# A change to a kernel

A Trainium2 kernel in raw Bass. Each change is traced through the code before it is run; then its result is given, and at the end why.

## The inputs

From the reference program:

~~~python
kernel_name = 'mk_gnn_resnorm_d2_gnn_r32_dc1c50'
~~~

The reference program's inputs, by name, type and shape:

~~~text
x: float32 [3125, 64]
src: int32 [103125]
dst: int32 [103125]
edge_type_32: int32 [103125]
L0_gnn_W: float32 [64, 64]
L0_gnn_b: float32 [64]
L1_gnn_basis: float32 [30, 64, 64]
L1_gnn_coeff: float32 [32, 30]
L1_gnn_self_weight: float32 [64, 64]
L1_gnn_bias: float32 [64]
~~~

## The kernel

This version passes the check below.

~~~python
from contextlib import ExitStack
from types import SimpleNamespace
import concourse.bass as bass
from concourse import mybir
N, D, E, R, B = 3125, 64, 103125, 32, 30
LO, HI = 125, 25
P = 128
J = 4
GE = J * P
NG = -(-E // GE)
C = -(-NG // P)
GP = C * P
NPAIR = NG // 2
NQUAD = NG // 4
ONE = LO
W = 18
KW = W * HI
ND = N + 19
Q2 = 2
KW2 = Q2 * LO
ROUND = 12582912.0
FAR = -1048576.0
EPS = 1e-5
TOPVAL = 1024.0
TINY = 1e-30
EXACT = 2048.0
DEG, HOP1, HOP2 = range(3)
HALVES = ((0, HI // 2 + 1), (HI // 2 + 1, HI))
RW = (R + 1) * D
KEYS, LOS, KEY2, ROWS = range(4)
def build(nc, x, src, dst, typ, w, b, basis, coeff, selfw, bias, out):
    fp32, i32 = mybir.dt.float32, mybir.dt.int32
    fp16 = mybir.dt.float16
    ALU, ACT, AX = mybir.AluOpType, mybir.ActivationFunctionType, mybir.AxisListType
    ctx = ExitStack()
    with ctx:
        def sb(name, shape, dt):
            return ctx.enter_context(nc.sbuf_tensor(name, shape, dt))
        def sem(name):
            return ctx.enter_context(nc.semaphore(name))
        rel_dram = nc.dram_tensor("rel_dram", (R, D, D), fp32, kind="Internal").ap()
        count_dram = nc.dram_tensor("count_dram", (HI, N), fp16, kind="Internal").ap()
        deg_dram = nc.dram_tensor("deg_dram", (N,), fp32, kind="Internal").ap()
        feature_dram = nc.dram_tensor("feature_dram", (N, D), fp32, kind="Internal").ap()
        table = nc.dram_tensor("table", (N * R, D), fp32, kind="Internal").ap()
        adj = sb("adj", [P, HI, ND], fp16)
        adj_flat = adj[:, :, :].rearrange("p h n -> p (h n)")
        def inside(first_hi, words, dt=fp32):
            start = first_hi * ND
            return adj_flat[:, start:start + 2 * words].bitcast(dt)
        TM = C * GE
        TAIL = 12
        def tm(n, dt=fp32):
            start = 18 * ND + n * 2 * TM
            return adj_flat[:, start:start + 2 * TM].bitcast(dt)
        raw = [tm(n, i32) for n in range(3)]
        srcF, typF, keyF, key2F, hiF, dstF = (tm(n) for n in range(3, 9))
        eid = adj_flat[:, 18 * ND + 9 * 2 * TM:18 * ND + 9 * 2 * TM + 2 * GE].bitcast(fp32)
        LISTS = 18 * ND + 3 * 2 * TM
        zero_first = adj_flat[:, 0:TAIL * ND].bitcast(fp32)
        zero_weights = adj_flat[:, TAIL * ND:18 * ND].bitcast(fp32)
        zero_raw = adj_flat[:, 18 * ND:LISTS].bitcast(fp32)
        zero_rest = adj_flat[:, LISTS + 4 * 2 * TM:HI * ND].bitcast(fp32)
        zero_lists = [adj_flat[:, LISTS + k * 4 * TM:LISTS + (k + 1) * 4 * TM].bitcast(fp32) for k in range(2)]
        basis_sb = inside(12, D * D)
        rel_sb = inside(15, D * D)
        oh2 = inside(0, 2 * J * KW2).rearrange("p (s j k) -> p s j k", s=2, j=J)
        got = inside(13, 4 * J * D).rearrange("p (s j d) -> p s j d", s=4, j=J)
        acc = inside(4, (HI + Q2) * D)
        y = inside(7, HI * D).rearrange("p (h d) -> p h d", h=HI)
        iota_2 = inside(9, KW2)
        y2 = inside(10, HI * D).rearrange("p (h d) -> p h d", h=HI)
        sources = inside(12, J * GP).rearrange("p (j g) -> p j g", j=J)
        key2_kept = inside(15, J * GP).rearrange("p (j g) -> p j g", j=J)
        columns_kept = inside(17, GP, i32)[32:33, :]
        ones = inside(18, HI * D).rearrange("p (h d) -> p h d", h=HI)
        u0 = sb("u0", [P, 2 * RW], fp16)
        split1 = u0[:, 0:HI * 2 * D].rearrange("p (h d) -> p h d", h=HI)
        xT = u0[0:D, 0:2 * J * P * 2].bitcast(fp32).rearrange("p (s n) -> p s n", s=2)
        rel16 = u0[:, :].rearrange("p (k n) -> p k n", k=2)
        u1 = sb("u1", [P, 4 * J * GP], fp16)
        split2 = u1[:, 0:HI * 2 * D].rearrange("p (h d) -> p h d", h=HI)
        keys = u1[:, 0:2 * J * GP].bitcast(fp32).rearrange("p (j g) -> p j g", j=J)
        los = u1[:, 2 * J * GP:4 * J * GP].bitcast(fp32).rearrange("p (j g) -> p j g", j=J)
        head = sb("head", [P, 2 * D + B + R], fp32)
        bvec, biasvec = head[:, 0:D], head[:, D:2 * D]
        wt, wsb = head[0:D, 0:D], head[0:D, D:2 * D]
        cfsb, cft = head[0:R, 2 * D:2 * D + B], head[0:B, 2 * D + B:]
        key2 = sb("key2", [P, J, GP], fp32)
        rows = sb("rows", [P, J, GP], fp32)
        prop = sb("prop", [P, HI, D], fp32)
        xs = sb("xs", [P, HI, D], fp32)
        u2 = sb("u2", [P, 2 * J * KW + 4 * J * P], fp16)
        relF = u2[:, 0:2 * RW].bitcast(fp32)
        ohk = u2[:, 0:2 * J * KW].rearrange("p (s j k) -> p s j k", s=2, j=J)
        ohl = u2[:, 2 * J * KW:].rearrange("p (s j k) -> p s j k", s=4, j=J)
        stage = u2[:, 0:4 * 2 * 512].bitcast(fp32).rearrange("p (s n) -> p s n", s=4)
        iota_k = sb("iota_k", [P, KW], fp16)
        ident = sb("ident", [P, P], fp32)
        sm = sb("sm", [P, 6], fp32)
        sm2 = sb("sm2", [P, 6], fp32)
        tabl = sb("tabl", [D, GP], i32)
        bases, columns = tabl[0:1, :], tabl[32:33, :]
        cnts = sb("cnts", [1, 2], fp32)
        passes = sb("passes", [1, 3], i32)
        dinv = sb("dinv", [P, HI], fp32)
        dinv2 = sb("dinv2", [P, HI], fp32)
        rind = sb("rind", [P, HI], fp32)
        divisor = sb("divisor", [P, HI], fp32)
        deg = sb("deg", [P, HI], fp32)
        u3 = sb("u3", [P, 7 * D], fp32)
        tmp = u3[:, 0:3 * D].rearrange("p (n d) -> p n d", n=3)
        x1 = u3[:, 3 * D:5 * D].rearrange("p (s d) -> p s d", s=2)
        x16 = u3[:, 5 * D:7 * D].bitcast(fp16).rearrange("p (s k d) -> p s k d", s=2, k=2)
        away4 = u0[:, 0:4 * J * LO].rearrange("p (s j k) -> p s j k", s=4, j=J)
        x1T = u2[:, 4 * 2 * 512:4 * 2 * 512 + 2 * P].rearrange("p (s n) -> p s n", s=2)
        ident16 = sb("ident16", [P, P], fp16)
        onesrow = u3[0:1, 3 * D:3 * D + P]
        top = sb("top", [P, 2], fp32)
        one_top = sb("one_top", [1, 4], fp32)
        scales = sb("scales", [P, 4], fp32)
        dinv_s = sb("dinv_s", [P, HI], fp32)
        stats = sb("stats", [P, 6], fp32)
        mv = sb("mv", [P, 4], fp32)
        rstd = sb("rstd", [P, 2], fp32)
        idx = sb("idx", [P, 4, J], i32)
        count_part = split1[:, :, 0:HI]
        degp = u2[:, 0:2 * HI].bitcast(fp32)
        degh = u2[0:HI, 2 * HI:2 * HI + 2 * LO].bitcast(fp32)
        mean = inside(6, 2 * HI)[:, 0:HI]
        var = inside(6, 2 * HI)[:, HI:]
        epsv = sb("epsv", [P, 1], fp32)
        ps = ctx.enter_context(nc.psum_tensor("ps", [P, 8, 512], fp32))
        ps16 = ps[:, 2, 0:P].bitcast(fp16)
        s_src, s_dst, s_typ = sem("s_src"), sem("s_dst"), sem("s_typ")
        s_pad = sem("s_pad")
        s_x, s_small, s_basis, s_self, s_rel, s_relw, s_bias = (sem(n) for n in ("s_x", "s_small", "s_basis", "s_self", "s_rel", "s_relw", "s_bias"))
        s_c0, s_ident, s_const, s_eid = (sem(n) for n in ("s_c0", "s_ident", "s_const", "s_eid"))
        s_head, s_wt, s_relps, s_relsb, s_xT, s_xTs, s_xw, s_xws = (sem(n) for n in ("s_head", "s_wt", "s_relps", "s_relsb", "s_xT", "s_xTs", "s_xw", "s_xws"))
        d_step = sem("d_step")
        s_keysF, s_keyT, s_keysb, s_rowT, s_rows, s_zero = (sem(n) for n in ("s_keysF", "s_keyT", "s_keysb", "s_rowT", "s_rows", "s_zero"))
        key_ready, win_done, win_free = (sem(n) for n in ("key_ready", "win_done", "win_free"))
        s_deg, s_prop, s_hop, s_hopfree, s_split2, s_var, s_std = (sem(n) for n in ("s_deg", "s_prop", "s_hop", "s_hopfree", "s_split2", "s_var", "s_std"))
        s_x1, s_x1ps, s_x1T, s_y, s_ysb, s_selfps, s_selfsb = (sem(n) for n in ("s_x1", "s_x1ps", "s_x1T", "s_y", "s_ysb", "s_selfps", "s_selfsb"))
        s_yout = [sem(f"s_yout{i}") for i in range(4)]
        s_adjfree, s_many, s_manyT, s_flag = (sem(n) for n in ("s_adjfree", "s_many", "s_manyT", "s_flag"))
        def sum_signals(name):
            one = SimpleNamespace()
            one.made, one.stored, one.iota, one.acc, one.step = (sem(f"{name}_{n}") for n in ("made", "stored", "iota", "acc", "step"))
            one.idx_ready, one.taken, one.oh_ready = (sem(f"{name}_{n}") for n in ("idx_ready", "taken", "oh_ready"))
            one.done, one.free, one.cleared = (sem(f"{name}_{n}") for n in ("done", "free", "cleared"))
            one.got = [sem(f"{name}_got{i}") for i in range(4)]
            return one
        MSG = sum_signals("msg")
        EDGE = [sum_signals(n) for n in ("deg", "hop1", "hop2")]
        s_cnt, s_degp, lo_ready, s_away, s_lo1 = (sem(n) for n in ("s_cnt", "s_degp", "lo_ready", "s_away", "s_lo1"))
        s_id16, s_rel16, s_top, s_topT, s_onetop, s_scale = (sem(n) for n in ("s_id16", "s_rel16", "s_top", "s_topT", "s_onetop", "s_scale"))
        s_fd, s_fv, s_fs, s_fin, s_out = sem("s_fd"), sem("s_fv"), sem("s_fs"), sem("s_fin"), sem("s_out")
        block = ctx.enter_context(nc.Block())
        FULL = E // GE
        TOP = FULL - P
        LAST = E - FULL * GE
        @block.sync
        def _(sp):
            sp.wait_ge(s_pad, 3)
            for a, r, s in ((dst, raw[1], s_dst), (src, raw[0], s_src), (typ, raw[2], s_typ)):
                v = r.rearrange("p (c e) -> p c e", c=C)
                sp.dma_start(v[:, 0, :], a[0:P * GE].rearrange("(p e) -> p e", p=P)).then_inc(s, 16)
                sp.dma_start(v[0:TOP, 1, :], a[P * GE:FULL * GE].rearrange("(p e) -> p e", e=GE)).then_inc(s, 16)
                sp.dma_start(v[TOP:TOP + 1, 1, 0:LAST], a[FULL * GE:E].rearrange("(p e) -> p e", p=1)).then_inc(s, 16)
            sp.wait_ge(s_relsb, 8)
            sp.dma_start(rel_dram.rearrange("r i o -> r (i o)"), rel_sb[0:R, :]).then_inc(s_relw, 16)
            sp.wait_ge(s_relw, 16)
            sp.wait_ge(s_xw, 7)
            sp.dma_start(bvec, b[None, :].to_broadcast([P, D])).then_inc(s_bias, 16)
            sp.dma_start(biasvec, bias[None, :].to_broadcast([P, D])).then_inc(s_bias, 16)
            sp.wait_ge(s_prop, 1)
            sp.dma_start(count_dram[None, :, :], adj[ONE:ONE + 1, :, 0:N]).then_inc(s_cnt, 16)
            sp.wait_ge(s_cnt, 16)
            sp.dma_start(count_part[0:LO], count_dram.rearrange("h (p m) -> p h m", p=LO)).then_inc(s_cnt, 16)
            sp.wait_ge(s_degp, 1)
            sp.dma_start(deg_dram.rearrange("(p m) -> p m", p=LO), degp[0:LO, :]).then_inc(s_cnt, 16)
            sp.wait_ge(s_cnt, 48)
            sp.dma_start(degh, deg_dram.rearrange("(h l) -> h l", l=LO)).then_inc(s_cnt, 16)
            sp.wait_ge(s_deg, 1)
            for half in (relF[0:D], relF[D:2 * D]):
                sp.dma_start(half[:, 0:R * D].rearrange("i (r o) -> i r o", r=R), rel_dram.rearrange("r i o -> i r o")).then_inc(s_rel, 16)
                sp.dma_start(half[:, R * D:(R + 1) * D], selfw).then_inc(s_rel, 16)
            sp.wait_ge(s_flag, 1)
            many = sp.value_load(passes[0:1, 2:3], min_val=0, max_val=1)
            for k, features in ((DEG, ones), (HOP1, prop), (HOP2, prop)):
                with sp.If(many != 0):
                    sp.wait_ge(EDGE[k].made, 1)
                    sp.dma_start(feature_dram.rearrange("(h l) d -> l h d", l=LO), features[0:LO, :, :]).then_inc(EDGE[k].stored, 16)
                    sp.wait_ge(EDGE[k].stored, 16)
            tv = table.rearrange("(n r) d -> n (r d)", r=R)
            for q in range(HI):
                for c in range(4):
                    sp.wait_ge(s_ysb, 4 * q + c + 1)
                    sp.dma_start(tv[q * LO:(q + 1) * LO, c * 512:(c + 1) * 512], stage[0:LO, c, :]).then_inc(s_yout[c], 16)
            for k, h in enumerate(HALVES):
                sp.wait_ge(s_fin, k + 1)
                sp.dma_start(out.rearrange("(h l) d -> l h d", l=LO)[:, h[0]:h[1], :], y[0:LO, h[0]:h[1], :]).then_inc(s_out, 16)
            sp.wait_ge(s_out, 32)
        @block.gpsimd
        def _(pool):
            pool.memset(raw[0], 0).then_inc(s_pad, 1)
            pool.memset(raw[1], N - 1).then_inc(s_pad, 1)
            pool.memset(raw[2], 0).then_inc(s_pad, 1)
            pool.memset(ident[:], 0.0).then_inc(s_c0, 1)
            pool.wait_ge(s_c0, 1)
            pool.affine_select(out=ident[:], in_=ident[:], compare_op=ALU.not_equal, fill=1.0, base=0,
                               pattern=[[-1, P]], channel_multiplier=1).then_inc(s_ident, 1)
            pool.iota(eid, [[1, GE]], base=P * GE - E, channel_multiplier=GE,
                      allow_small_or_imprecise_dtypes=True).then_inc(s_eid, 1)
            pool.iota(iota_k[:], [[1, KW]], base=0, channel_multiplier=0, allow_small_or_imprecise_dtypes=True).then_inc(s_const, 1)
            pool.memset(onesrow, 1.0).then_inc(s_c0, 1)
            pool.memset(ohl, 0.0).then_inc(s_c0, 1)
            pool.wait_ge(s_c0, 3)
            pool.memset(ohl[:, :, :, ONE:ONE + 1], 1.0).then_inc(s_lo1, 1)
            pool.memset(epsv[:], EPS).then_inc(s_const, 1)
            pool.memset(zero_first, 0.0).then_inc(s_zero, 1)
            pool.wait_ge(s_relw, 16)
            pool.memset(zero_weights, 0.0).then_inc(s_zero, 1)
            pool.wait_ge(s_keysF, 3)
            pool.memset(zero_raw, 0.0).then_inc(s_zero, 1)
            pool.memset(zero_rest, 0.0).then_inc(s_zero, 1)
            pool.wait_ge(s_keyT, 4)
            pool.memset(zero_lists[0], 0.0).then_inc(s_zero, 1)
            def gather_all(S, rows_of):
                m2 = pool.value_load(passes[0:1, 1:2], min_val=1, max_val=N)
                with pool.Fori(0, m2) as v:
                    def gather(g, s):
                        pool.wait_ge(S.idx_ready, v * NG + g + 1)
                        pool.sem_inc(S.taken, 1)
                        for j in range(J):
                            pool.indirect_dma_start(got[:, s, j, :], None, rows_of,
                                                    bass.IndirectOffsetOnAxis(ap=idx[:, s, j:j + 1], axis=0)).then_inc(S.got[s], 16)
                    with pool.Fori(0, NQUAD) as i:
                        for s in range(4):
                            gather(i * 4 + s, s)
                    for s in range(2):
                        gather(NQUAD * 4 + s, s)
            pool.wait_ge(s_flag, 1)
            many = pool.value_load(passes[0:1, 2:3], min_val=0, max_val=1)
            for S in EDGE:
                with pool.If(many != 0):
                    pool.wait_ge(S.made, 1)
                    pool.iota(iota_2, [[1, KW2]], base=0, channel_multiplier=0, allow_small_or_imprecise_dtypes=True).then_inc(S.iota, 1)
                    pool.wait_ge(S.stored, 16)
                    gather_all(S, feature_dram)
            for c in range(4):
                pool.wait_ge(s_yout[c], 16 * HI)
            pool.iota(iota_2, [[1, KW2]], base=0, channel_multiplier=0, allow_small_or_imprecise_dtypes=True).then_inc(MSG.iota, 1)
            gather_all(MSG, table)
        @block.scalar
        def _(act):
            act.dma_start(wsb, w).then_inc(s_small, 16)
            act.dma_start(cfsb, coeff).then_inc(s_small, 16)
            act.dma_start(xs[0:LO, :, :], x.rearrange("(h l) d -> l h d", l=LO)).then_inc(s_x, 16)
            act.dma_start(basis_sb[0:B, :], basis.rearrange("b i o -> b (i o)")).then_inc(s_basis, 16)
            act.wait_ge(s_head, 2)
            act.copy(wt, ps[0:D, 0, 0:D]).then_inc(s_wt, 1)
            act.copy(cft, ps[0:B, 1, 0:R]).then_inc(s_wt, 1)
            for k in range(8):
                act.wait_ge(s_relps, k + 1)
                act.copy(rel_sb[0:R, k * 512:(k + 1) * 512], ps[0:R, 2 + k % 2, :]).then_inc(s_relsb, 1)
            def x_copy(k):
                n = min(4, HI - 4 * k)
                act.wait_ge(s_xT, k + 1)
                if k >= 2:
                    act.wait_ge(s_xw, k - 1)
                act.copy(xT[:, k % 2, 0:n * LO], ps[0:D, k % 2, 0:n * LO]).then_inc(s_xTs, 1)
            for k in range(7):
                n = min(4, HI - 4 * k)
                if k == 0:
                    x_copy(0)
                if k < 6:
                    x_copy(k + 1)
                act.wait_ge(s_xw, k + 1)
                act.copy(prop[0:LO, 4 * k:4 * k + n, :], ps[0:LO, 6 + k % 2, 0:n * D].rearrange("p (n d) -> p n d", n=n)).then_inc(s_xws, 1)
            act.wait_ge(s_rows, 1)
            m1 = act.value_load(passes[0:1, 0:1], min_val=1, max_val=N)
            act.wait_ge(s_keysb, 4)
            act.wait_ge(s_const, 2)
            act.wait_ge(s_lo1, 1)
            act.sem_inc(lo_ready, 4)
            with act.Fori(0, m1) as v:
                def distance(g, s):
                    act.wait_ge(lo_ready, v * NG + g + 1)
                    for j in range(J):
                        last = act.activation(away4[:, s, j, :], iota_k[:, 0:LO], ACT.Abs, bias=los[:, j, bass.ds(g, 1)])
                    last.then_inc(s_away, 1)
                def one_hot(g, s):
                    act.wait_ge(s_away, v * NG + g + 1)
                    act.wait_ge(win_done, v * NG + g + 1)
                    act.activation(ohl[:, s, :, 0:LO], away4[:, s, :, :], ACT.Relu, scale=-1.0, bias=1.0).then_inc(lo_ready, 1)
                act.wait_ge(lo_ready, v * NG + 4)
                act.wait_ge(win_done, v * NG + 4)
                distance(0, 0)
                with act.Fori(0, NQUAD) as i:
                    for s in range(4):
                        distance(i * 4 + s + 1, (s + 1) % 4)
                        one_hot(i * 4 + s, s)
                distance(NG - 1, 1)
                one_hot(NG - 2, 0)
                one_hot(NG - 1, 1)
            def number_all(S, of):
                m2 = act.value_load(passes[0:1, 1:2], min_val=1, max_val=N)
                with act.Fori(0, m2) as v:
                    def number(g, s):
                        act.wait_ge(S.done, v * NG + g + 1)
                        act.copy(idx[:, s, :], of[:, :, bass.ds(g, 1)].rearrange("p j o -> p (j o)")).then_inc(S.idx_ready, 1)
                    act.wait_ge(S.done, v * NG + 4)
                    with act.Fori(0, NQUAD) as i:
                        for s in range(4):
                            number(i * 4 + s, s)
                    for s in range(2):
                        number(NQUAD * 4 + s, s)
            act.wait_ge(s_flag, 1)
            many = act.value_load(passes[0:1, 2:3], min_val=0, max_val=1)
            for k in (DEG, HOP1, HOP2):
                with act.If(many != 0):
                    act.wait_ge(EDGE[k].made, 1)
                    number_all(EDGE[k], sources)
                if k == DEG:
                    act.wait_ge(s_var, 1)
                    act.activation(dinv[:], deg[:], ACT.Sqrt).then_inc(s_std, 1)
            def deviation(q):
                act.wait_ge(s_var, q + 2)
                act.activation(rstd[0:LO, q % 2:q % 2 + 1], mv[0:LO, 2 * (q % 2) + 1:2 * (q % 2) + 2], ACT.Sqrt, bias=epsv[0:LO, :]).then_inc(s_std, 1)
            deviation(0)
            for q in range(HI):
                act.wait_ge(s_x1ps, q + 1)
                act.copy(x1T[:, q % 2, 0:LO], ps16[:, 0:LO]).then_inc(s_x1T, 1)
                if q < HI - 1:
                    deviation(q + 1)
                for c in range(4):
                    act.wait_ge(s_y, 4 * q + c + 1)
                    if q >= 1:
                        act.wait_ge(s_yout[c], 16 * q)
                    act.activation(stage[0:LO, c, :], ps[0:LO, 3 + c, :], ACT.Copy, scale=scales[0:LO, 3:4]).then_inc(s_ysb, 1)
            number_all(MSG, rows)
            def squares(k):
                h = HALVES[k]
                act.wait_ge(s_fv, k + 1)
                act.activation(y2[0:LO, h[0]:h[1], :], y[0:LO, h[0]:h[1], :], ACT.Square).then_inc(s_fs, 1)
            def deviations(k):
                g = var[0:LO, HALVES[k][0]:HALVES[k][1]]
                act.wait_ge(s_fv, 3 + k)
                act.activation(g, g, ACT.Sqrt, bias=epsv[0:LO, :], scale=1.0 / D).then_inc(s_fd, 1)
            squares(0)
            squares(1)
            deviations(0)
            deviations(1)
        @block.tensor
        def _(pe):
            pe.wait_ge(s_ident, 1)
            pe.wait_ge(s_small, 32)
            pe.transpose(ps[0:D, 0, 0:D], wsb, ident[0:D, 0:D]).then_inc(s_head, 1)
            pe.transpose(ps[0:B, 1, 0:R], cfsb, ident[0:R, 0:R]).then_inc(s_head, 1)
            pe.wait_ge(s_wt, 2)
            pe.wait_ge(s_basis, 16)
            for k in range(8):
                if k >= 2:
                    pe.wait_ge(s_relsb, k - 1)
                pe.matmul(ps[0:R, 2 + k % 2, :], cft, basis_sb[0:B, k * 512:(k + 1) * 512], start=True, stop=True).then_inc(s_relps, 1)
            pe.wait_ge(s_relsb, 8)
            def greatest(k):
                pe.wait_ge(s_top, k + 1)
                pe.transpose(ps[0:1, 2, 0:P], top[:, k:k + 1], ident[:]).then_inc(s_topT, 1)
                pe.wait_ge(s_onetop, k + 1)
                pe.matmul(ps[:, 2, 0:2], onesrow, one_top[0:1, 2 * k:2 * k + 2], start=True, stop=True).then_inc(s_topT, 1)
            pe.wait_ge(s_keysF, 1)
            for k in range(6):
                last = pe.transpose(ps[0:1, k // 4, (k % 4) * P:(k % 4 + 1) * P], sm[:, k:k + 1], ident[:])
            last.then_inc(s_rowT, 1)
            for k, (arr, need) in enumerate(((srcF, 2), (typF, 2), (keyF, 3), (key2F, 3))):
                pe.wait_ge(s_keysF, need)
                v = arr.rearrange("p (c j e) -> p c j e", c=C, j=J)
                for c in range(C):
                    t = 2 + (2 * k + c) % 4
                    if 2 * k + c >= 4 and c == 0:
                        pe.wait_ge(s_keysb, k - 1)
                    for j in range(J):
                        last = pe.transpose(ps[:, t, j * P:(j + 1) * P], v[:, c, j, :], ident[:])
                    last.then_inc(s_keyT, 1)
            pe.wait_ge(s_x, 16)
            def x_transpose(k):
                n = min(4, HI - 4 * k)
                if k >= 2:
                    pe.wait_ge(s_xTs, k - 1)
                for m in range(n):
                    last = pe.transpose(ps[0:D, k % 2, m * LO:(m + 1) * LO], xs[0:LO, 4 * k + m, :], ident[0:LO, 0:LO])
                last.then_inc(s_xT, 1)
            pe.wait_ge(s_rows, 1)
            x_transpose(0)
            for k in range(7):
                if k < 6:
                    x_transpose(k + 1)
                n = min(4, HI - 4 * k)
                pe.wait_ge(s_xTs, k + 1)
                if k >= 2:
                    pe.wait_ge(s_xws, k - 1)
                for m in range(n):
                    last = pe.matmul(ps[0:LO, 6 + k % 2, m * D:(m + 1) * D], xT[:, k % 2, m * LO:(m + 1) * LO], wt, start=True, stop=True)
                last.then_inc(s_xw, 1)
            pe.wait_ge(s_rows, 1)
            m1 = pe.value_load(passes[0:1, 0:1], min_val=1, max_val=N)
            pe.wait_ge(s_keysb, 4)
            pe.sem_inc(win_done, 4)
            with pe.Fori(0, m1) as v:
                def window(g, s):
                    o = s % 2
                    pe.wait_ge(lo_ready, v * NG + g + 5)
                    pe.wait_ge(key_ready, v * NG + g + 1)
                    pe.wait_ge(win_free, v * NG + g + 1)
                    for j in range(J):
                        last = pe.matmul(ps[:, o, 0:KW], ohl[:, s, j, :], ohk[:, o, j, :], start=(j == 0), stop=(j == J - 1))
                    last.then_inc(win_done, 1)
                with pe.Fori(0, NQUAD) as i:
                    for s in range(4):
                        window(i * 4 + s, s)
                for s in range(2):
                    window(NQUAD * 4 + s, s)
            def add_up_all(S):
                m2 = pe.value_load(passes[0:1, 1:2], min_val=1, max_val=N)
                pe.sem_inc(S.done, 4)
                with pe.Fori(0, m2) as v:
                    def add_up(g, s, nth):
                        o = s % 2
                        pe.wait_ge(S.oh_ready, v * NG + g + 1)
                        pe.wait_ge(S.free, v * NG + g + 1)
                        pe.wait_ge(S.got[s], nth * (16 * J))
                        for j in range(J):
                            for h in range(Q2):
                                last = pe.matmul(ps[0:LO, 2 * o + h, 0:D], oh2[:, o, j, h * LO:(h + 1) * LO], got[:, s, j, :],
                                                 start=(j == 0), stop=(j == J - 1))
                        last.then_inc(S.done, 1)
                    with pe.Fori(0, NQUAD) as i:
                        for s in range(4):
                            add_up(i * 4 + s, s, v * (NQUAD + (s < 2)) + i + 1)
                    for s in range(2):
                        add_up(NQUAD * 4 + s, s, v * (NQUAD + 1) + NQUAD + 1)
            greatest(0)
            pe.wait_ge(s_many, 1)
            pe.transpose(ps[0:1, 3, 0:P], top[:, 1:2], ident[:]).then_inc(s_manyT, 1)
            pe.wait_ge(s_scale, 1)
            pe.wait_ge(s_cnt, 64)
            pe.transpose(ps[0:LO, 2, 0:HI], degh, ident[0:HI, 0:HI]).then_inc(s_deg, 1)
            pe.wait_ge(s_flag, 1)
            many = pe.value_load(passes[0:1, 2:3], min_val=0, max_val=1)
            def edge_by_edge(k):
                with pe.If(many != 0):
                    pe.wait_ge(EDGE[k].made, 1)
                    add_up_all(EDGE[k])
                    pe.wait_ge(EDGE[k].cleared, 1)
            edge_by_edge(DEG)
            def hop(q, parts, n):
                if n >= 2:
                    pe.wait_ge(s_hopfree, n - 1)
                for h in range(HI):
                    last = pe.matmul(ps[0:LO, n % 2, 0:2 * D], adj[:, h, q * LO:(q + 1) * LO], parts[:, h, :], start=(h == 0), stop=(h == HI - 1))
                last.then_inc(s_hop, 1)
            pe.wait_ge(s_prop, 2)
            edge_by_edge(HOP1)
            for q in range(HI):
                hop(q, split1, q)
                if q == 4:
                    greatest(1)
            pe.wait_ge(s_split2, HI)
            edge_by_edge(HOP2)
            hop(0, split2, HI)
            hop(1, split2, HI + 1)
            for q in range(HI):
                if q == 0:
                    pe.wait_ge(s_rel16, 1)
                if q == 0:
                    pe.wait_ge(s_id16, 1)
                pe.wait_ge(s_x1, q + 1)
                pe.transpose(ps16[:, 0:LO], x16[0:LO, q % 2, :, :].rearrange("p t d -> p (t d)"), ident16[0:LO, 0:LO]).then_inc(s_x1ps, 1)
                if q < HI - 2:
                    hop(q + 2, split2, HI + q + 2)
                pe.wait_ge(s_x1T, q + 1)
                for c in range(4):
                    if q >= 1:
                        pe.wait_ge(s_ysb, 4 * (q - 1) + c + 1)
                    for k in range(2):
                        last = pe.matmul(ps[0:LO, 3 + c, :], x1T[:, q % 2, 0:LO], rel16[:, k, c * 512:(c + 1) * 512], start=(k == 0), stop=(k == 1))
                    last.then_inc(s_y, 1)
                if q >= 1:
                    pe.wait_ge(s_selfsb, q)
                for k in range(2):
                    last = pe.matmul(ps[0:LO, 7, 0:D], x1T[:, q % 2, 0:LO], rel16[:, k, R * D:RW], start=(k == 0), stop=(k == 1))
                last.then_inc(s_selfps, 1)
            pe.wait_ge(s_selfsb, HI)
            pe.wait_ge(s_ysb, 4 * HI)
            add_up_all(MSG)
        @block.vector
        def _(dve):
            steps = [0]
            def step(ins):
                steps[0] += 1
                ins.then_inc(d_step, 1)
                dve.wait_ge(d_step, steps[0])
            def chunked(a, c):
                return a.rearrange("p (c e) -> p c e", c=C)[:, c, :]
            dve.wait_ge(s_ident, 1)
            dve.tensor_copy(ident16[:], ident[:]).then_inc(s_id16, 1)
            dve.wait_ge(s_dst, 48)
            step(dve.tensor_copy(dstF, raw[1]))
            dve.tensor_reduce(sm[:, 0:2], dstF.rearrange("p (c e) -> p c e", c=C), axis=AX.X, op=ALU.min)
            step(dve.tensor_reduce(sm2[:, 0:2], dstF.rearrange("p (c e) -> p c e", c=C), axis=AX.X, op=ALU.max))
            step(dve.tensor_scalar(sm2[:, 2:4], sm[:, 0:2], 1.0 / LO, 0.5 / LO - 0.5, ALU.mult, ALU.add))
            step(dve.tensor_scalar(sm[:, 2:4], sm2[:, 2:4], ROUND, -ROUND, ALU.add, ALU.add))
            step(dve.tensor_scalar(sm2[:, 4:6], sm[:, 2:4], float(LO), None, ALU.mult))
            step(dve.tensor_tensor(sm2[:, 2:4], sm2[:, 0:2], sm[:, 0:2], ALU.subtract))
            step(dve.tensor_tensor(sm2[:, 0:2], sm2[:, 0:2], sm2[:, 4:6], ALU.subtract))
            step(dve.tensor_reduce(sm[:, 4:5], sm2[:, 2:4], axis=AX.X, op=ALU.max))
            dve.tensor_reduce(sm[:, 5:6], sm2[:, 0:2], axis=AX.X, op=ALU.max).then_inc(s_keysF, 1)
            dve.wait_ge(s_src, 48)
            step(dve.tensor_copy(srcF, raw[0]))
            step(dve.tensor_scalar(keyF, srcF, 1.0 / LO, 0.5 / LO - 0.5, ALU.mult, ALU.add))
            step(dve.tensor_scalar(hiF, keyF, ROUND, -ROUND, ALU.add, ALU.add))
            dve.wait_ge(s_typ, 48)
            step(dve.tensor_copy(typF, raw[2]))
            step(dve.scalar_tensor_tensor(typF, srcF, float(R), typF, ALU.mult, ALU.add))
            step(dve.scalar_tensor_tensor(srcF, hiF, float(LO), srcF, ALU.mult, ALU.subtract))
            dve.nop().then_inc(s_keysF, 1)
            for c in range(C):
                dve.tensor_scalar(chunked(key2F, c), chunked(dstF, c), sm2[:, 4 + c:5 + c], None, ALU.subtract)
                step(dve.tensor_scalar(chunked(keyF, c), chunked(dstF, c), sm[:, c:c + 1], None, ALU.subtract))
            dve.wait_ge(s_eid, 1)
            step(dve.scalar_tensor_tensor(keyF, keyF, float(HI), hiF, ALU.mult, ALU.add))
            step(dve.tensor_scalar(eid, eid, 0.0, FAR, ALU.is_ge, ALU.mult))
            dve.tensor_tensor(chunked(keyF, 1), chunked(keyF, 1), eid, ALU.add)
            step(dve.tensor_tensor(chunked(key2F, 1), chunked(key2F, 1), eid, ALU.add))
            dve.nop().then_inc(s_keysF, 1)
            dve.wait_ge(s_rowT, 1)
            dve.tensor_copy(bases, ps[0:1, 0, 0:GP])
            dve.tensor_scalar(columns, ps[0:1, 0, GP:2 * GP], float(D), None, ALU.mult)
            step(dve.tensor_reduce(cnts[:], ps[0:1, 1, 0:2 * P].rearrange("p (k n) -> p k n", k=2), axis=AX.X, op=ALU.max))
            dve.tensor_scalar(cnts[0:1, 0:1], cnts[0:1, 0:1], 1.0 / W, 0.5 / W - 0.5, ALU.mult, ALU.add)
            step(dve.tensor_scalar(cnts[0:1, 1:2], cnts[0:1, 1:2], 1.0 / KW2, 0.5 / KW2 - 0.5, ALU.mult, ALU.add))
            step(dve.tensor_scalar(cnts[:], cnts[:], ROUND, -ROUND, ALU.add, ALU.add))
            step(dve.tensor_scalar(passes[0:1, 0:2], cnts[:], 1.0, None, ALU.add))
            dve.nop().then_inc(s_rows, 1)
            for k, to in enumerate((los, rows, keys, key2)):
                for c in range(C):
                    dve.wait_ge(s_keyT, 2 * k + c + 1)
                    last = dve.tensor_copy(to[:, :, c * P:(c + 1) * P],
                                           ps[:, 2 + (2 * k + c) % 4, :].rearrange("p (j n) -> p j n", j=J))
                step(last)
                dve.nop().then_inc(s_keysb, 1)
            dve.memset(zero_lists[1], 0.0).then_inc(s_zero, 1)
            m1 = dve.value_load(passes[0:1, 0:1], min_val=1, max_val=N)
            dve.wait_ge(s_const, 2)
            dve.wait_ge(s_zero, 6)
            dve.sem_inc(win_free, 2)
            with dve.Fori(0, m1) as v:
                def one_hots(g, s):
                    for j in range(J):
                        last = dve.tensor_scalar(ohk[:, s, j, :], iota_k[:], keys[:, j, bass.ds(g, 1)], None, ALU.is_equal)
                    last.then_inc(key_ready, 1)
                def add_window(g, s, done):
                    base = dve.value_load(bases[0:1, bass.ds(g, 1)], min_val=0, max_val=N)
                    dve.wait_ge(win_done, done + 4)
                    dve.wait_ge(win_free, done + 1)
                    a = adj[:, :, bass.ds(base, W)]
                    dve.tensor_tensor(a, a, ps[:, s, 0:KW].rearrange("p (n h) -> p h n", h=HI), ALU.add).then_inc(win_free, 1)
                one_hots(0, 0)
                with dve.Fori(0, NPAIR - 1) as i:
                    g = i * 2
                    one_hots(g + 1, 1)
                    add_window(g, 0, v * NG + g + 1)
                    one_hots(g + 2, 0)
                    add_window(g + 1, 1, v * NG + g + 2)
                one_hots(NG - 1, 1)
                add_window(NG - 2, 0, v * NG + NG - 1)
                add_window(NG - 1, 1, v * NG + NG)
                dve.tensor_scalar(keys, keys, -float(KW), None, ALU.add).then_inc(s_adjfree, 1)
                dve.tensor_scalar(bases, bases, float(W), float(N), ALU.add, ALU.min).then_inc(s_adjfree, 1)
                dve.wait_ge(s_adjfree, v * 2 + 2)
            step(dve.memset(deg[:], 1.0))
            dve.nop().then_inc(s_prop, 1)
            def magnitude(k, of, want):
                step(dve.tensor_reduce(top[:, k:k + 1] if want == P else top[0:want, k:k + 1], of, axis=AX.XY if len(of.shape) == 3 else AX.X, op=ALU.max, apply_absolute_value=True))
                dve.nop().then_inc(s_top, 1)
            def scale(k):
                dve.wait_ge(s_topT, 2 * k + 1)
                a, c = one_top[0:1, 2 * k:2 * k + 1], one_top[0:1, 2 * k + 1:2 * k + 2]
                step(dve.tensor_reduce(a, ps[0:1, 2, 0:P], axis=AX.X, op=ALU.max))
                step(dve.tensor_scalar(c, a, TINY, 1.0 / TOPVAL, ALU.max, ALU.mult))
                step(dve.reciprocal(a, c))
                dve.nop().then_inc(s_onetop, 1)
                dve.wait_ge(s_topT, 2 * k + 2)
                step(dve.tensor_copy(scales[:, 2 * k:2 * k + 2], ps[:, 2, 0:2]))
                dve.nop().then_inc(s_scale, 1)
            dve.wait_ge(s_xws, 7)
            step(dve.memset(top[:], 0.0))
            magnitude(0, prop[0:LO].rearrange("p h d -> p (h d)"), LO)
            scale(0)
            step(dve.tensor_scalar(prop[0:LO], prop[0:LO], scales[0:LO, 0:1], None, ALU.mult))
            a3 = acc[0:LO, 0:HI * D].rearrange("p (h d) -> p h d", h=HI)
            def sum_all(S):
                m2 = dve.value_load(passes[0:1, 1:2], min_val=1, max_val=N)
                dve.wait_ge(S.iota, 1)
                dve.sem_inc(S.free, 2)
                with dve.Fori(0, m2) as v:
                    def one_hots2(g, s, n):
                        dve.wait_ge(S.done, n + 2)
                        dve.tensor_tensor(oh2[:, s, :, :], iota_2[:, None, :].to_broadcast([P, J, KW2]),
                                          key2[:, :, bass.ds(g, 1)].to_broadcast([P, J, KW2]), ALU.is_equal).then_inc(S.oh_ready, 1)
                    def add_message(g, s, done):
                        col = dve.value_load(columns[0:1, bass.ds(g, 1)], min_val=0, max_val=HI * D)
                        dve.wait_ge(S.done, done + 4)
                        dve.wait_ge(S.free, done + 1)
                        a = acc[0:LO, bass.ds(col, Q2 * D)].rearrange("p (q d) -> p q d", q=Q2)
                        dve.tensor_tensor(a, a, ps[0:LO, 2 * s:2 * s + 2, 0:D], ALU.add).then_inc(S.free, 1)
                    one_hots2(0, 0, v * NG + 1)
                    with dve.Fori(0, NPAIR - 1) as i:
                        g = i * 2
                        one_hots2(g + 1, 1, v * NG + g + 2)
                        add_message(g, 0, v * NG + g + 1)
                        one_hots2(g + 2, 0, v * NG + g + 3)
                        add_message(g + 1, 1, v * NG + g + 2)
                    one_hots2(NG - 1, 1, v * NG + NG)
                    add_message(NG - 2, 0, v * NG + NG - 1)
                    add_message(NG - 1, 1, v * NG + NG)
                    dve.tensor_scalar(key2[:], key2[:], -float(KW2), None, ALU.add).then_inc(S.acc, 1)
                    dve.tensor_scalar(columns, columns, float(Q2 * D), float(HI * D), ALU.add, ALU.min).then_inc(S.acc, 1)
                    dve.wait_ge(S.acc, v * 2 + 2)
            dve.wait_ge(s_cnt, 32)
            step(dve.tensor_reduce(degp[0:LO, :], count_part[0:LO].rearrange("p h m -> p m h"), axis=AX.X, op=ALU.add))
            dve.nop().then_inc(s_degp, 1)
            step(dve.tensor_reduce(top[0:LO, 1:2], count_part[0:LO], axis=AX.XY, op=ALU.max))
            step(dve.tensor_scalar(top[0:LO, 1:2], top[0:LO, 1:2], EXACT, None, ALU.is_ge))
            dve.nop().then_inc(s_many, 1)
            dve.wait_ge(s_manyT, 1)
            step(dve.tensor_reduce(cnts[0:1, 0:1], ps[0:1, 3, 0:P], axis=AX.X, op=ALU.max))
            step(dve.tensor_copy(passes[0:1, 2:3], cnts[0:1, 0:1]))
            dve.nop().then_inc(s_flag, 1)
            many = dve.value_load(passes[0:1, 2:3], min_val=0, max_val=1)
            dve.memset(split1, 0.0)
            step(dve.memset(split2, 0.0))
            dve.wait_ge(s_deg, 1)
            step(dve.tensor_scalar(divisor[0:LO, :], ps[0:LO, 2, 0:HI], 1.0, None, ALU.max))
            step(dve.tensor_scalar(deg[0:LO, :], ps[0:LO, 2, 0:HI], 1.0, None, ALU.add))
            def edge_by_edge(k, use):
                with dve.If(many != 0):
                    S = EDGE[k]
                    count = [0]
                    def then(ins):
                        count[0] += 1
                        ins.then_inc(S.step, 1)
                        dve.wait_ge(S.step, count[0])
                    then(dve.tensor_scalar(sources, rows[:], 1.0 / R, 0.5 / R - 0.5, ALU.mult, ALU.add))
                    then(dve.tensor_scalar(sources, sources, ROUND, -ROUND, ALU.add, ALU.add))
                    then(dve.tensor_copy(key2_kept, key2[:]))
                    then(dve.tensor_copy(columns_kept, columns))
                    then(dve.memset(acc, 0.0))
                    if k == DEG:
                        then(dve.memset(ones, 1.0))
                    dve.nop().then_inc(S.made, 1)
                    sum_all(S)
                    then(dve.tensor_copy(key2[:], key2_kept))
                    then(dve.tensor_copy(columns, columns_kept))
                    use(then)
                    then(dve.memset(adj_flat[:, :], 0.0))
                    dve.nop().then_inc(S.cleared, 1)
            def use_degrees(then):
                degrees = a3[:, :, 0]
                then(dve.tensor_scalar(divisor[0:LO, :], degrees, 1.0, None, ALU.max))
                then(dve.tensor_scalar(deg[0:LO, :], degrees, 1.0, None, ALU.add))
            def use_sums(then):
                then(dve.tensor_tensor(prop[0:LO], prop[0:LO], a3, ALU.add))
            edge_by_edge(DEG, use_degrees)
            dve.nop().then_inc(s_var, 1)
            step(dve.reciprocal(rind[0:LO, :], divisor[0:LO, :]))
            dve.wait_ge(s_std, 1)
            step(dve.reciprocal(dinv[:], dinv[:]))
            dve.tensor_tensor(dinv2[:], dinv[:], dinv[:], ALU.mult)
            dve.tensor_scalar(dinv_s[:], dinv[:], scales[:, 1:2], None, ALU.mult)
            def over_blocks(a):
                return a[0:LO, :, None].to_broadcast([LO, HI, D])
            def two_parts(to, of):
                step(dve.tensor_copy(to(0), of))
                step(dve.tensor_tensor(to(1), of, to(0), ALU.subtract))
            step(dve.tensor_tensor(prop[0:LO], prop[0:LO], over_blocks(dinv), ALU.mult))
            two_parts(lambda k: split1[0:LO, :, k * D:(k + 1) * D], prop[0:LO, :, :])
            dve.nop().then_inc(s_prop, 1)
            edge_by_edge(HOP1, use_sums)
            step(dve.tensor_tensor(prop[0:LO], prop[0:LO], over_blocks(dinv2), ALU.mult))
            def hop_sum(n):
                dve.wait_ge(s_hop, n + 1)
                step(dve.tensor_reduce(tmp[0:LO, 0, :], ps[0:LO, n % 2, 0:2 * D].rearrange("p (k d) -> p d k", k=2), axis=AX.X, op=ALU.add))
                dve.nop().then_inc(s_hopfree, 1)
            for q in range(HI):
                hop_sum(q)
                step(dve.scalar_tensor_tensor(prop[0:LO, q, :], tmp[0:LO, 0, :], dinv2[0:LO, q:q + 1], prop[0:LO, q, :], ALU.mult, ALU.add))
                two_parts(lambda k: split2[0:LO, q, k * D:(k + 1) * D], prop[0:LO, q, :])
                dve.nop().then_inc(s_split2, 1)
                if q == 3:
                    dve.wait_ge(s_rel, 64)
                    magnitude(1, relF, P)
                if q == 4:
                    scale(1)
            edge_by_edge(HOP2, use_sums)
            dve.wait_ge(s_bias, 32)
            step(dve.tensor_tensor(prop[0:LO], prop[0:LO], over_blocks(dinv_s), ALU.mult))
            step(dve.tensor_tensor(prop[0:LO], prop[0:LO], bvec[0:LO, None, :].to_broadcast([LO, HI, D]), ALU.add))
            step(dve.tensor_scalar(rel16[:, 0, :], relF, scales[:, 2:3], None, ALU.mult))
            step(dve.scalar_tensor_tensor(rel16[:, 1, :], relF, scales[:, 2:3], rel16[:, 0, :], ALU.mult, ALU.subtract))
            dve.nop().then_inc(s_rel16, 1)
            def self_part(q):
                step(dve.tensor_tensor(xs[0:LO, q, :], x1[0:LO, q % 2, :], biasvec[0:LO, :], ALU.add))
                dve.wait_ge(s_selfps, q + 1)
                dve.scalar_tensor_tensor(xs[0:LO, q, :], ps[0:LO, 7, 0:D], scales[0:LO, 3:4], xs[0:LO, q, :], ALU.mult, ALU.add).then_inc(s_selfsb, 1)
            for q in range(HI):
                hop_sum(HI + q)
                step(dve.scalar_tensor_tensor(tmp[0:LO, 0, :], tmp[0:LO, 0, :], dinv_s[0:LO, q:q + 1], prop[0:LO, q, :], ALU.mult, ALU.add))
                step(dve.scalar_tensor_tensor(tmp[0:LO, 1, :], tmp[0:LO, 0, :], 0.0, xs[0:LO, q, :], ALU.max, ALU.add))
                step(dve.bn_stats(stats[0:LO, :], tmp[0:LO, 1, :]))
                dve.bn_aggr(mv[0:LO, 2 * (q % 2):2 * (q % 2) + 2], stats[0:LO, :]).then_inc(s_var, 1)
                dve.wait_ge(s_std, q + 2)
                step(dve.reciprocal(rstd[0:LO, q % 2:q % 2 + 1], rstd[0:LO, q % 2:q % 2 + 1]))
                step(dve.tensor_scalar(x1[0:LO, q % 2, :], tmp[0:LO, 1, :], mv[0:LO, 2 * (q % 2):2 * (q % 2) + 1], rstd[0:LO, q % 2:q % 2 + 1], ALU.subtract, ALU.mult))
                if q >= 2:
                    dve.wait_ge(s_x1ps, q - 1)
                two_parts(lambda k: x16[0:LO, q % 2, k, :], x1[0:LO, q % 2, :])
                dve.nop().then_inc(s_x1, 1)
                if q >= 1:
                    self_part(q - 1)
            self_part(HI - 1)
            dve.wait_ge(s_selfsb, HI)
            dve.memset(acc[:, HI * D:], 0.0)
            step(dve.tensor_tensor(a3, xs[0:LO], over_blocks(divisor), ALU.mult))
            sum_all(MSG)
            def over(a, h):
                return a[0:LO, h[0]:h[1], None].to_broadcast([LO, h[1] - h[0], D])
            for h in HALVES:
                yh, m = y[0:LO, h[0]:h[1], :], mean[0:LO, h[0]:h[1]]
                step(dve.tensor_reduce(m, a3[:, h[0]:h[1], :], axis=AX.X, op=ALU.add))
                step(dve.tensor_scalar(m, m, 1.0 / D, None, ALU.mult))
                step(dve.tensor_tensor(yh, a3[:, h[0]:h[1], :], over(mean, h), ALU.subtract))
                dve.nop().then_inc(s_fv, 1)
            for k, h in enumerate(HALVES):
                g, rd = var[0:LO, h[0]:h[1]], rind[0:LO, h[0]:h[1]]
                dve.wait_ge(s_fs, k + 1)
                step(dve.tensor_reduce(g, y2[0:LO, h[0]:h[1], :], axis=AX.X, op=ALU.add))
                step(dve.tensor_tensor(g, g, rd, ALU.mult))
                step(dve.tensor_tensor(g, g, rd, ALU.mult))
                dve.nop().then_inc(s_fv, 1)
                dve.wait_ge(s_fd, k + 1)
                step(dve.reciprocal(g, g))
                step(dve.tensor_tensor(g, g, rd, ALU.mult))
                yh = y[0:LO, h[0]:h[1], :]
                step(dve.tensor_tensor(yh, yh, over(var, h), ALU.mult))
                dve.nop().then_inc(s_fin, 1)
_INS = ['x', 'src', 'dst', 'edge_type_32', 'L0_gnn_W', 'L0_gnn_b', 'L1_gnn_basis', 'L1_gnn_coeff', 'L1_gnn_self_weight', 'L1_gnn_bias']
def kernel(**inputs):
    import numpy as _np
    import concourse.bacc as _bacc
    from concourse import mybir as _mybir
    from concourse.bass_utils import run_bass_kernel_spmd as _run
    nc = _bacc.Bacc("TRN2", target_bir_lowering=False, num_devices=1)
    arrays, args = {}, []
    for name in _INS:
        a = _np.ascontiguousarray(inputs[name])
        arrays[f"in_{name}"] = a
        args.append(nc.dram_tensor(f"in_{name}", a.shape, _mybir.dt.from_np(a.dtype), kind="ExternalInput").ap())
    out = nc.dram_tensor("out", (N, D), _mybir.dt.float32, kind="ExternalOutput").ap()
    build(nc, *args, out)
    r = _run(nc, [arrays], core_ids=[0])
    return r.results[0]["out"]
~~~

## The check

Each version is built for the chip and then run in the instruction-level simulator with its race detector on. The run must end, and the outputs must be finite and agree with the reference within bounds. A version can fail by a data race, a semaphore race, a deadlock, NaN or inf, wrong values, a read of memory that it has not written, or a refusal by the build. The simulator fills memory that was never written with NaN and refuses most reads of bytes that still belong to an earlier tile.

## Change 1, to the kernel above

~~~diff
--- before.py
+++ after.py
@@ -11,6 +11,7 @@
 C = -(-NG // P)
 GP = C * P
 NPAIR = NG // 2
+AHEAD = 3
 NQUAD = NG // 4
 ONE = LO
 W = 18
@@ -92,8 +93,9 @@
         xs = sb("xs", [P, HI, D], fp32)
         u2 = sb("u2", [P, 2 * J * KW + 4 * J * P], fp16)
         relF = u2[:, 0:2 * RW].bitcast(fp32)
-        ohk = u2[:, 0:2 * J * KW].rearrange("p (s j k) -> p s j k", s=2, j=J)
-        ohl = u2[:, 2 * J * KW:].rearrange("p (s j k) -> p s j k", s=4, j=J)
+        ohk = [u[:, k * J * KW:(k + 1) * J * KW].rearrange("p (j k) -> p j k", j=J) for u in (u2, u0) for k in range(2)]
+        away = [u[:, 2 * J * KW:2 * J * KW + J * LO].rearrange("p (j k) -> p j k", j=J) for u in (u2, u0)]
+        ohl = u2[:, 2 * J * KW + J * LO:2 * J * KW + J * LO + 2 * J * P].rearrange("p (s j k) -> p s j k", s=2, j=J)
         stage = u2[:, 0:4 * 2 * 512].bitcast(fp32).rearrange("p (s n) -> p s n", s=4)
         iota_k = sb("iota_k", [P, KW], fp16)
         ident = sb("ident", [P, P], fp32)
@@ -112,7 +114,6 @@
         tmp = u3[:, 0:3 * D].rearrange("p (n d) -> p n d", n=3)
         x1 = u3[:, 3 * D:5 * D].rearrange("p (s d) -> p s d", s=2)
         x16 = u3[:, 5 * D:7 * D].bitcast(fp16).rearrange("p (s k d) -> p s k d", s=2, k=2)
-        away4 = u0[:, 0:4 * J * LO].rearrange("p (s j k) -> p s j k", s=4, j=J)
         x1T = u2[:, 4 * 2 * 512:4 * 2 * 512 + 2 * P].rearrange("p (s n) -> p s n", s=2)
         ident16 = sb("ident16", [P, P], fp16)
         onesrow = u3[0:1, 3 * D:3 * D + P]
@@ -287,21 +288,19 @@
             act.sem_inc(lo_ready, 4)
             with act.Fori(0, m1) as v:
                 def distance(g, s):
-                    act.wait_ge(lo_ready, v * NG + g + 1)
+                    act.wait_ge(lo_ready, v * NG + g + 3)
                     for j in range(J):
-                        last = act.activation(away4[:, s, j, :], iota_k[:, 0:LO], ACT.Abs, bias=los[:, j, bass.ds(g, 1)])
+                        last = act.activation(away[s][:, j, :], iota_k[:, 0:LO], ACT.Abs, bias=los[:, j, bass.ds(g, 1)])
                     last.then_inc(s_away, 1)
                 def one_hot(g, s):
                     act.wait_ge(s_away, v * NG + g + 1)
-                    act.wait_ge(win_done, v * NG + g + 1)
-                    act.activation(ohl[:, s, :, 0:LO], away4[:, s, :, :], ACT.Relu, scale=-1.0, bias=1.0).then_inc(lo_ready, 1)
-                act.wait_ge(lo_ready, v * NG + 4)
-                act.wait_ge(win_done, v * NG + 4)
+                    act.wait_ge(win_done, v * NG + g + 3)
+                    act.activation(ohl[:, s, :, 0:LO], away[s], ACT.Relu, scale=-1.0, bias=1.0).then_inc(lo_ready, 1)
                 distance(0, 0)
-                with act.Fori(0, NQUAD) as i:
-                    for s in range(4):
-                        distance(i * 4 + s + 1, (s + 1) % 4)
-                        one_hot(i * 4 + s, s)
+                with act.Fori(0, NPAIR - 1) as i:
+                    for s in range(2):
+                        distance(i * 2 + s + 1, (s + 1) % 2)
+                        one_hot(i * 2 + s, s)
                 distance(NG - 1, 1)
                 one_hot(NG - 2, 0)
                 one_hot(NG - 1, 1)
@@ -411,12 +410,11 @@
             pe.sem_inc(win_done, 4)
             with pe.Fori(0, m1) as v:
                 def window(g, s):
-                    o = s % 2
                     pe.wait_ge(lo_ready, v * NG + g + 5)
                     pe.wait_ge(key_ready, v * NG + g + 1)
                     pe.wait_ge(win_free, v * NG + g + 1)
                     for j in range(J):
-                        last = pe.matmul(ps[:, o, 0:KW], ohl[:, s, j, :], ohk[:, o, j, :], start=(j == 0), stop=(j == J - 1))
+                        last = pe.matmul(ps[:, s, 0:KW], ohl[:, s % 2, j, :], ohk[s][:, j, :], start=(j == 0), stop=(j == J - 1))
                     last.then_inc(win_done, 1)
                 with pe.Fori(0, NQUAD) as i:
                     for s in range(4):
@@ -556,28 +554,30 @@
             m1 = dve.value_load(passes[0:1, 0:1], min_val=1, max_val=N)
             dve.wait_ge(s_const, 2)
             dve.wait_ge(s_zero, 6)
-            dve.sem_inc(win_free, 2)
+            dve.wait_ge(s_xw, 7)
+            dve.sem_inc(win_free, 4)
             with dve.Fori(0, m1) as v:
                 def one_hots(g, s):
                     for j in range(J):
-                        last = dve.tensor_scalar(ohk[:, s, j, :], iota_k[:], keys[:, j, bass.ds(g, 1)], None, ALU.is_equal)
+                        last = dve.tensor_scalar(ohk[s][:, j, :], iota_k[:], keys[:, j, bass.ds(g, 1)], None, ALU.is_equal)
                     last.then_inc(key_ready, 1)
                 def add_window(g, s, done):
                     base = dve.value_load(bases[0:1, bass.ds(g, 1)], min_val=0, max_val=N)
                     dve.wait_ge(win_done, done + 4)
-                    dve.wait_ge(win_free, done + 1)
+                    dve.wait_ge(win_free, done + 3)
                     a = adj[:, :, bass.ds(base, W)]
                     dve.tensor_tensor(a, a, ps[:, s, 0:KW].rearrange("p (n h) -> p h n", h=HI), ALU.add).then_inc(win_free, 1)
-                one_hots(0, 0)
-                with dve.Fori(0, NPAIR - 1) as i:
-                    g = i * 2
-                    one_hots(g + 1, 1)
-                    add_window(g, 0, v * NG + g + 1)
-                    one_hots(g + 2, 0)
-                    add_window(g + 1, 1, v * NG + g + 2)
-                one_hots(NG - 1, 1)
-                add_window(NG - 2, 0, v * NG + NG - 1)
-                add_window(NG - 1, 1, v * NG + NG)
+                for g in range(AHEAD):
+                    one_hots(g, g)
+                with dve.Fori(0, NQUAD - 1) as i:
+                    for s in range(4):
+                        g = i * 4 + s
+                        one_hots(g + AHEAD, (s + AHEAD) % 4)
+                        add_window(g, s, v * NG + g + 1)
+                for g in range(4 * (NQUAD - 1), NG):
+                    if g + AHEAD < NG:
+                        one_hots(g + AHEAD, (g + AHEAD) % 4)
+                    add_window(g, g % 4, v * NG + g + 1)
                 dve.tensor_scalar(keys, keys, -float(KW), None, ALU.add).then_inc(s_adjfree, 1)
                 dve.tensor_scalar(bases, bases, float(W), float(N), ALU.add, ALU.min).then_inc(s_adjfree, 1)
                 dve.wait_ge(s_adjfree, v * 2 + 2)
~~~

### Trace

1. The hunks in order.
 - Constant `AHEAD = 3` is added.
 - `ohk` becomes four views: two in `u2`, two in `u0`. `away` becomes two views (`u2`, `u0`), and `ohl` shrinks from four slots to two inside `u2`.
 - `away4` in `u0` goes.
 - ACT: the `lo_ready` wait in `distance` and the `win_done` wait in `one_hot` change, two pass-head waits go, and the loop goes by two.
 - PE: `window` writes PSUM bank `s` (0 to 3), reading `ohl[:, s % 2]` and `ohk[s]`.
 - DVE: a new wait on `s_xw`, `win_free` seeded with 4, `add_window` waiting `done + 3`, and one-hots three groups ahead.

2. Constants: NG = 202, NPAIR = 101, NQUAD = 50, KW = 450, J*KW = 1800, J*LO = 500. `u2` has 3600 + 2048 = 5648 fp16 elements and `u0` has 2*33*64 = 4224. In `u2`: `ohk` at 0..1800 and 1800..3600, `away[0]` at 3600..4100, `ohl` at 4100..5124. In `u0`: `ohk` at 0..3600, `away[1]` at 3600..4100. All fit, none overlap, and every start is a multiple of 2 bytes, which the Trainium skill's SBUF page asks of a 16-bit operand.

3. Who fills the new views? `pool.memset(ohl, 0.0)` now covers both slots, then `ohl[:, :, :, ONE:ONE + 1]` gets 1.0 after `pool.wait_ge(s_c0, 3)`, and ACT waits `s_lo1`. ACT fills columns 0..124, so PE's 128 columns are all written. `away[s]` has shape [P, 4, 125], matching the Relu output. `ohk[s]` is written for all four j before `key_ready`. Elements 5124..5648 of `u2` lost their memset, but `relF` ends at 4224, `stage` at 4096 and `x1T` at 4352. Nobody reads the tail.

4. Does `ohk[2]` or `ohk[3]` in `u0` trample `xT` (partitions 0..63, elements 0..2048)? PE reads `xT` in seven matmul groups, each ending in `last.then_inc(s_xw, 1)`. DVE now has `dve.wait_ge(s_xw, 7)` before any one-hot. Matmuls complete in program order (Trainium skill, TensorE page), so all reads are finished; PE had waited `s_xTs`, so ACT's writes are too. Can that wait hang? Group 7 needs `s_rows`, `s_xTs` and `s_xws`, plus the key transposes with `s_keysb`. DVE gives its share before this wait, and ACT's x copies precede its own window loop. No cycle there.

5. ACT, n = v*202 + g. `lo_ready` is 4 plus completed one_hots. `distance(g)` waits n+3, hence one_hots 0..n-2 complete; n-2 was the last reader of `away[g % 2]`. At n=0: 3 against 4, passes. In the loop `distance(g+1)` waits n+4 with n one_hots done: exactly met. `one_hot(g)` waits `win_done` n+3, with `win_done` at 4 plus windows, so window n-2 is complete, the previous reader of `ohl[g % 2]`. Its `away` input is covered by `s_away` n+1.
 Trips: i=0 gives distance(1), one_hot(0), distance(2), one_hot(1). The last, i=99, gives distance(199), one_hot(198), distance(200), one_hot(199). The tail gives distance(201) in slot 1, waiting 204 = 4 + 200, then one_hot(200) and one_hot(201).

6. Do the removed pass-head waits leave a gap? With four slots, 202 % 4 = 2 broke the rotation between passes. With two slots 202 is even: pass 1's `distance(0)` waits 205, meaning one_hot 200 is done, the last reader of `away[0]`. `one_hot(0)` waits `win_done` 205, meaning window 200 is done, the last reader of `ohl[0]`. The parity carries over, so the removed waits are not missed.

7. PE window n waits `lo_ready` n+5 (one_hot n complete), `key_ready` n+1, and `win_free` n+1 against 4 + adds, so add n-4 is complete. Within a pass that is the previous reader of bank g % 4. Across passes, window n=202 writes bank 0, last read by add 200, whereas `win_free` 203 only proves adds through 198. Is bank 0 overwritten early? `key_ready` 203 comes from pass 1's `one_hots(0, 0)`, which DVE issues after `add_window(201)` and after `dve.wait_ge(s_adjfree, v * 2 + 2)`, incremented by instructions following all adds on the strictly FIFO engine. The same covers n=203 (bank 1) and later ones, so the rotation break is harmless.

8. DVE: before the loop, one_hots 0, 1, 2 go to slots 0, 1, 2. Trip g=0: one_hots(3) in slot 3, then add(0) waiting `win_done` 5. Trip g=1: one_hots(4) in slot 0; window 0 was its reader and add(0) waited for it. In general one_hots(g+3) uses the slot of window g-1, whose completion add(g-1) awaited. Middle trip i=24, g=96: one_hots(99) in slot 3 follows add(95). Last trip i=48: g=192..195, one_hots to 198. Tail: g=196, 197, 198 make 199, 200, 201, and adds 196..201 use g % 4 = 0,1,2,3,0,1. All 202 are covered once. The next pass's first three one-hots reuse slots 0..2 after add(201) awaited every window.

9. The adj accumulation reads its own previous result: add n waits `win_free` done+3 = n+4 against 4 + adds, so n adds are complete. Same-engine read-after-write is held by a semaphore, as the Trainium skill's VectorE page requires. `base` is at most 3125, and 3125 + 18 = 3143 is below ND = 3144.

10. Banks 2 and 3 are new to the windows. Earlier users: relation products (PE waits `s_relsb` 8) and key transposes on banks 2..5, read by DVE and closed by `s_keysb` 4, awaited by PE before the loop. ACT's `x_copy` reads banks 0 and 1; its `s_xTs` was awaited by the x matmuls. Later users: `greatest(0)` on bank 2 waits `s_top`, and the flag transpose on bank 3 waits `s_many`, both after DVE's loop. During the loop PE and DVE differ in bank, by step 7. ACT touches no PSUM then.

11. Later tenants of `u0` and `u2`. The `count_part` DMA into `u0` waits `s_prop` 1, which follows add(201), so PE's reads of `ohk[2]` and `ohk[3]` are complete. Its highest element is 24*128 + 24, clear of `away[1]` at 3600. `relF` covers `away[0]` and part of `ohl`, but loads after `s_deg`; the last ACT read precedes window 201 through `lo_ready`.

12. Semaphore shape: `win_free` is raised only by DVE, `lo_ready` only by ACT, `win_done` only by PE. Each seed precedes the loop's increments on its own engine, so no count can be met by mixed sources. Deadlock: window g needs key g, issued before add(g-3) or in the prologue; one_hot g needs window g-2; add(g) needs window g. All dependences point to earlier groups or to an earlier stage of the same group.

13. Forecast: no fault found. The riskiest new accesses are the `u0` one-hots over `xT`, closed by `dve.wait_ge(s_xw, 7)`, and bank reuse across passes, closed by `pe.wait_ge(key_ready, v * NG + g + 1)`. The residual doubt is a builder limit from the longer unrolled DVE body, on which the printed lines give no evidence.

Verdict before the run: it passes the check (chance of passing: 92 in 100).

### Result

The version passed the check.

## Why change 1 passed

A near version failed with a data race:

~~~text
RaceCondition: Single-core race (core 0)
WRITE(u0) without proper synchronization with prior op READ(u0) which is PE instruction #98, but this WRITE is only synchronized with PE instructions through #48.
Prior Instruction I-2061 :  PE Matmult wait:S[s_xws]>=5 out=[dt.float32@ps_set+3072:[[4096, 125], [1, 64]]] in=[dt.float32@head_set:[[190, 64], [1, 64]], dt.float32@u0_set:[[2112, 64], [1, 125]]] start_tensor_calc=True stop_tensor_calc=True tile_size=(64, 128) tile_position=(0, 0)  update:S[s_xw]++1
[cut]
~~~

From that version to this one:

~~~diff
--- before.py
+++ after.py
@@ -555,4 +555,5 @@
             dve.wait_ge(s_const, 2)
             dve.wait_ge(s_zero, 6)
+            dve.wait_ge(s_xw, 7)
             dve.sem_inc(win_free, 4)
             with dve.Fori(0, m1) as v:
~~~

The place most easily broken is `u0`. This change puts two of the four `ohk` views there, at fp16 elements 0..1800 and 1800..3600. `xT` occupies 0..2048 on partitions 0..63 and PE's x matmuls read it.

DVE's opening one-hots write `ohk[2]` before any `win_done` wait, so nothing later in the loop can order them. `dve.wait_ge(s_xw, 7)` does: the seventh group's last matmul raises `s_xw` to 7, and the TensorE page says matmuls complete in program order.

The near version lacks only that line. Its message names a PE read of `u0` with `wait:S[s_xws]>=5`, which is k = 6, writing bank 6 (`ps_set+3072`). Counting transposes and matmuls gives 2 + 8 + 6 + 32 = 48 through the key transposes, the last PE work DVE had awaited through `s_keyT`, and 25 + 25 more make 98. The printed part of the message does not name the writer; it is likely DVE's one-hot into `ohk[2]`, since ACT itself waits `s_xw` up to 7.

In the passing kernel before the change, DVE's `ohk` lay in `u2`, and the `u0` writer `away4` belonged to ACT, which had awaited `s_xw` 7. The rule, that a write needs proper synchronization with the prior read, comes from the message. The race was not run on a chip.

The trace in hindsight. Step 4 decided it: it found the `ohk`/`xT` overlap and closed it with `dve.wait_ge(s_xw, 7)`, exactly the line whose absence fails the near version. Recounted: 203 against 4 plus adds proves adds through 198, and 204 = 4 + 200 holds for `distance(201)`. Step 13 left a guess, "a builder limit from the longer unrolled DVE body"; the pass settles it, since the build accepted the version. The pass also agrees with steps 6 and 7 on the removed pass-head waits and bank reuse, though it does not show how many passes the test inputs need.

To carry over. When a buffer is moved into memory that another engine read earlier, check that the new writing engine itself waits for that last read before its first write, including the writes a deeper prologue issues ahead of any loop wait.
